# A change to a kernel

A Trainium2 kernel in raw Bass. Each change is traced through the code before it is run; then its result is given, and at the end why.

## The inputs

The reference program's inputs, by name, type and shape:

~~~text
x: float32 [4, 256, 256]
itok_BxS_13_99985: int32 [4, 256]
ctx_2048: float32 [4, 256, 256]
L0_ffn_Wg: float32 [8, 256]
L0_ffn_W1: float32 [8, 176, 256]
L0_ffn_W2: float32 [8, 176, 256]
L0_ffn_W3: float32 [8, 256, 176]
~~~

## The kernel

This version passes the check below.

~~~python
from contextlib import ExitStack
import concourse.bass as bass
from concourse import mybir
from concourse.alu_op_type import AluOpType as ALU
F32 = mybir.dt.float32
F32R = mybir.dt.float32r
I32 = mybir.dt.int32
U32 = mybir.dt.uint32
ACT = mybir.ActivationFunctionType
P = 128
TOKENS, D = 1024, 256
TILES = TOKENS // P
HALF_TILES = TILES // 2
HALF = HALF_TILES * P
KD = D // P
VOCAB, EXPERTS1, FF1 = 12500, 4, 256
EXPERTS2, FF2 = 8, 176
CHUNKS = (EXPERTS1 * FF1 // P, EXPERTS2 * FF2 // P)
ROWS = (P // EXPERTS1, P // EXPERTS2)
UPS = (1, 2)
UP_COLS = tuple(n * KD * P for n in UPS)
PIECE = tuple(n + D for n in UP_COLS)
LAG = 2
EPS = 1e-5
RING = 8
WARM = (4, 4)
RSQRT_SEED = 0x5F3759DF - 0x400000 - 2**31
NEWTON_STEPS = 3
PER_EXPERT = VOCAB // EXPERTS1
STEPS = [(b, h, c) for b in range(2) for h in range(2) for c in range(CHUNKS[b])]
FIRST = {(b, h): STEPS.index((b, h, 0)) for b in range(2) for h in range(2)}
LAST = {(b, h): FIRST[b, h] + CHUNKS[b] - 1 for b in range(2) for h in range(2)}
NSTEPS = len(STEPS)
SPLIT_AT = {q: (0, q + 2) for q in range(CHUNKS[0] - 2)}
SPLIT_AT |= {FIRST[0, 1] + 2 * c: (1, c) for c in range(4)}
SPLIT_AT |= {FIRST[1, 0] + c - 4: (1, c) for c in range(4, CHUNKS[1])}
C_IDENT, C_IOTA = 0, P
CONSTS = P + EXPERTS2
def ffn_moe(nc, x, token_ids, weights1, weights2, router, consts, out):
    x_v = x.rearrange("(p t) d -> p t d", t=TILES)
    out_v = out.rearrange("(p t) d -> p t d", t=TILES)
    ctx = ExitStack()
    with ctx:
        def sb(name, shape, dt=F32):
            return ctx.enter_context(nc.sbuf_tensor(name, shape, dt))
        def sem(name):
            return ctx.enter_context(nc.semaphore(name))
        x_sb = sb("x_sb", [P, TILES, D])
        x2_sb = sb("x2_sb", [P, TILES, D])
        norm = sb("norm", [P, HALF_TILES, D])
        out_sb = x_sb
        ids_sb = sb("ids_sb", [P, TILES], I32)
        consts_sb = sb("consts_sb", [P, CONSTS])
        router_raw = sb("router_raw", [P, KD, EXPERTS2])
        router_hl = sb("router_hl", [P, KD, 2, EXPERTS2], F32R)
        raw = sb("raw", [P, RING, PIECE[1]])
        w_hi = (sb("w_hi1", [P, CHUNKS[0], PIECE[0]], F32R), sb("w_hi2", [P, CHUNKS[1], PIECE[1]], F32R))
        w_lo = (sb("w_lo1", [P, CHUNKS[0], PIECE[0]], F32R), sb("w_lo2", [P, CHUNKS[1], PIECE[1]], F32R))
        hT_hi = sb("hT_hi", [P, 2, KD, HALF], F32R)
        hT_lo = sb("hT_lo", [P, 2, KD, HALF], F32R)
        gate = sb("gate", [P, 2, HALF])
        gate_rows = sb("gate_rows", [P, TILES, P])
        silu = sb("silu", [P, 2, HALF])
        gated = sb("gated", [P, 2, HALF])
        act = sb("act", [P, 2, HALF])
        act_hi = sb("act_hi", [P, 2, HALF], F32R)
        act_lo = sb("act_lo", [P, 2, HALF], F32R)
        reached = sb("reached", [P, EXPERTS1 + 1, TILES])
        one_hot = sb("one_hot", [P, EXPERTS1, TILES])
        stats = sb("stats", [P, TILES, 6])
        mv = sb("mv", [P, HALF_TILES, 2])
        var = sb("var", [P, HALF_TILES])
        seed = sb("seed", [P, HALF_TILES], I32)
        rstd = sb("rstd", [P, HALF_TILES])
        newton = sb("newton", [P, HALF_TILES])
        score_part = sb("score_part", [P, HALF_TILES, EXPERTS2])
        score = sb("score", [P, HALF_TILES, EXPERTS2])
        top = sb("top", [P, HALF_TILES, 8])
        top_i = sb("top_i", [P, HALF_TILES, 8], U32)
        gap = sb("gap", [P, HALF_TILES])
        th = sb("th", [P, HALF_TILES])
        prob = sb("prob", [P, 2, HALF_TILES])
        pick = sb("pick", [P, 2, HALF_TILES, EXPERTS2])
        w_tok = sb("w_tok", [P, HALF_TILES, EXPERTS2])
        z = [ctx.enter_context(nc.psum_tensor(f"z{i}", [P, HALF], F32)) for i in range(4)]
        y = [[ctx.enter_context(nc.psum_tensor(f"y{h}{i}", [P, 2 * D], F32)) for i in range(2)] for h in range(2)]
        x_in = [sem(f"x_in{i}") for i in range(TILES // 2)]
        ids_in, consts_in, router_in = sem("ids_in"), sem("consts_in"), sem("router_in")
        w_in = [[sem(f"w_in{b}_{c}") for c in range(CHUNKS[b])] for b in range(2)]
        w_hi_done, w_lo_pool, w_lo_vector = sem("w_hi_done"), sem("w_lo_pool"), sem("w_lo_vector")
        router_split = sem("router_split")
        pool_chain, dve_chain = sem("pool_chain"), sem("dve_chain")
        gate_rows_done = sem("gate_rows_done")
        gate_T, gate_done = sem("gate_T"), sem("gate_done")
        norm_done, norm_T, hT_hi_done, hT_lo_done = sem("norm_done"), sem("norm_T"), sem("hT_hi_done"), sem("hT_lo_done")
        scored, gap_done, th_done = sem("scored"), sem("gap_done"), sem("th_done")
        up_done, silu_done, gated_done, act_done = sem("up_done"), sem("silu_done"), sem("gated_done"), sem("act_done")
        act_hi_done, act_lo_done, down_done = sem("act_hi_done"), sem("act_lo_done"), sem("down_done")
        y_read, out_ready, stored = sem("y_read"), sem("out_ready"), sem("stored")
        block = ctx.enter_context(nc.Block())
        ident = consts_sb[:, C_IDENT:C_IDENT + P]
        iota = consts_sb[:, C_IOTA:C_IOTA + EXPERTS2]
        def piece_no(b, c):
            return b * CHUNKS[0] + c + 1
        def lo_by_vector(b, c):
            return b == 0 and c % 2 == 1
        def wait_lo(engine, b, c):
            if lo_by_vector(b, c):
                engine.wait_ge(w_lo_vector, c // 2 + 1)
            elif b == 0:
                engine.wait_ge(w_lo_pool, c // 2 + 1)
            else:
                engine.wait_ge(w_lo_pool, CHUNKS[0] // 2 + c + 1)
        def raw_piece(b, c):
            return raw[:, (piece_no(b, c) - 1) % RING, 0:PIECE[b]]
        def ln_no(b, h):
            return 2 * b + h
        def gate_bank(b, h):
            return y[1][h] if b == 0 else y[h][0]
        def tiles_of(h):
            return range(h * HALF_TILES, (h + 1) * HALF_TILES)
        @block.sync
        def _(sp):
            def load_piece(b, c):
                if piece_no(b, c) > RING:
                    n = piece_no(b, c) - RING - 1
                    wait_lo(sp, *((0, n) if n < CHUNKS[0] else (1, n - CHUNKS[0])))
                sp.dma_start(raw_piece(b, c), (weights1, weights2)[b][:, c, :]).then_inc(w_in[b][c], 16)
            def load_x(i):
                sp.dma_start(x_sb[:, 2 * i:2 * i + 2, :], x_v[:, 2 * i:2 * i + 2, :]).then_inc(x_in[i], 16)
            load_x(0)
            load_x(1)
            sp.dma_start(consts_sb[:], consts).then_inc(consts_in, 16)
            sp.dma_start(ids_sb[:], token_ids).then_inc(ids_in, 16)
            for c in range(3):
                load_piece(0, c)
            load_x(2)
            load_x(3)
            for c in range(3, CHUNKS[0]):
                load_piece(0, c)
            sp.dma_start(router_raw[:], router).then_inc(router_in, 16)
            for c in range(CHUNKS[1]):
                load_piece(1, c)
            for n in range(4):
                sp.wait_ge(out_ready, n + 1)
                sp.dma_start(out_v[:, 2 * n:2 * n + 2, :], out_sb[:, 2 * n:2 * n + 2, :]).then_inc(stored, 16)
            sp.wait_ge(stored, 64)
        @block.gpsimd
        def _(pool):
            def weight_lo(b, c):
                pool.wait_ge(w_hi_done, piece_no(b, c))
                nc.gpsimd.tensor_tensor(w_lo[b][:, c, :], raw_piece(b, c), w_hi[b][:, c, :].bitcast(F32),
                                        ALU.subtract).then_inc(w_lo_pool, 1)
            nc.gpsimd.memset(reached[:, 0, :], 1.0).then_inc(pool_chain, 1)
            nc.gpsimd.memset(reached[:, EXPERTS1, :], 0.0).then_inc(pool_chain, 1)
            pool.wait_ge(ids_in, 16)
            for e in range(1, EXPERTS1):
                nc.gpsimd.tensor_scalar(reached[:, e, :], ids_sb[:], float(e * PER_EXPERT), None, ALU.is_ge)\
                    .then_inc(pool_chain, 1)
            pool.wait_ge(pool_chain, EXPERTS1 + 1)
            nc.gpsimd.tensor_tensor(one_hot[:], reached[:, 0:EXPERTS1, :], reached[:, 1:, :], ALU.subtract)\
                .then_inc(pool_chain, 1)
            weight_lo(0, 0)
            pool.wait_ge(pool_chain, EXPERTS1 + 2)
            for h in range(2):
                t0 = h * HALF_TILES
                rows = gate_rows[:, t0:t0 + HALF_TILES, :].rearrange("p t (e r) -> p t e r", r=ROWS[0])
                picks = one_hot[:, :, t0:t0 + HALF_TILES].rearrange("p e t -> p t e").unsqueeze(3)
                nc.gpsimd.tensor_copy(rows, picks.to_broadcast([P, HALF_TILES, EXPERTS1, ROWS[0]]))\
                    .then_inc(gate_rows_done, 1)
            for q, (b, h, c) in enumerate(STEPS):
                if b == 0:
                    pool.wait_ge(silu_done, q + 1)
                    if q >= 2:
                        pool.wait_ge(act_done, q - 1)
                    if c == 0:
                        pool.wait_ge(gate_done, ln_no(b, h) + 1)
                    nc.gpsimd.tensor_tensor(gated[:, q % 2, :], silu[:, q % 2, :], gate[:, h, :], ALU.mult)\
                        .then_inc(gated_done, 1)
                if q in SPLIT_AT and not lo_by_vector(*SPLIT_AT[q]):
                    weight_lo(*SPLIT_AT[q])
        @block.scalar
        def _(act_e):
            def weight_hi(b, c):
                act_e.wait_ge(w_in[b][c], 16)
                nc.scalar.copy(w_hi[b][:, c, :], raw_piece(b, c)).then_inc(w_hi_done, 1)
            def tokens_hi(b, h):
                for k in range(KD):
                    act_e.wait_ge(norm_T, KD * ln_no(b, h) + k + 1)
                    if b == 1 and k == 0:
                        act_e.wait_ge(up_done, LAST[0, h] + 1)
                    nc.scalar.copy(hT_hi[:, h, k, :], y[h][k][:]).then_inc(hT_hi_done, 1)
            def gates_out(b, h):
                act_e.wait_ge(gate_T, ln_no(b, h) + 1)
                if b == 1:
                    act_e.wait_ge(gated_done, LAST[0, h] + 1)
                nc.scalar.copy(gate[:, h, :], gate_bank(b, h)[:]).then_inc(gate_done, 1)
            def round_act(q):
                act_e.wait_ge(act_done, q + 1)
                if q >= 2:
                    act_e.wait_ge(down_done, q - 1)
                nc.scalar.copy(act_hi[:, q % 2, :], act[:, q % 2, :]).then_inc(act_hi_done, 1)
            nc.scalar.preload_act_table(ACT.Silu)
            weight_hi(0, 0)
            weight_hi(0, 1)
            tokens_hi(0, 0)
            gates_out(0, 0)
            gates_out(0, 1)
            for q, (b, h, c) in enumerate(STEPS):
                act_e.wait_ge(up_done, q + 1)
                if q >= 2:
                    act_e.wait_ge(act_done, q - 1)
                nc.scalar.activation(silu[:, q % 2, :], z[2 * (q % 2)][:], ACT.Silu).then_inc(silu_done, 1)
                if q >= 1:
                    round_act(q - 1)
                if (b, h, c) == (0, 0, 3):
                    act_e.wait_ge(router_in, 16)
                    nc.scalar.copy(router_hl[:, :, 0, :], router_raw[:]).then_inc(router_split, 1)
                if (b, h, c) == (0, 0, 4):
                    tokens_hi(0, 1)
                for hh in range(2):
                    q0 = LAST[0, hh] + 1
                    if q == q0 + 5:
                        tokens_hi(1, hh)
                    if q == q0 + 6:
                        act_e.wait_ge(gap_done, hh + 1)
                        nc.scalar.activation(th[:], gap[:], ACT.Tanh, scale=0.5).then_inc(th_done, 1)
                    if q == q0 + 8:
                        gates_out(1, hh)
                if q in SPLIT_AT:
                    weight_hi(*SPLIT_AT[q])
            round_act(NSTEPS - 1)
        @block.vector
        def _(dve):
            chain = [0]
            def link(ins):
                chain[0] += 1
                ins.then_inc(dve_chain, 1)
                dve.wait_ge(dve_chain, chain[0])
            def statistics(h, src):
                tiles = tiles_of(h)
                for t in tiles:
                    if src is x_sb and t % 2 == 0:
                        dve.wait_ge(x_in[t // 2], 16)
                    last = nc.vector.bn_stats(stats[:, t, :], src[:, t, :])
                link(last)
                for i, t in enumerate(tiles):
                    last = nc.vector.bn_aggr(mv[:, i, :], stats[:, t, :])
                link(last)
            def inverse_deviation():
                link(nc.vector.tensor_scalar(var[:], mv[:, :, 1], EPS, 0.5, ALU.add, ALU.mult))
                link(nc.vector.tensor_scalar(seed[:], var[:].bitcast(I32), 1, None, ALU.logical_shift_right))
                link(nc.vector.tensor_scalar(rstd[:].bitcast(I32), seed[:], -1.0, float(RSQRT_SEED), ALU.mult, ALU.add))
                for _ in range(NEWTON_STEPS):
                    link(nc.vector.tensor_tensor(newton[:], rstd[:], rstd[:], ALU.mult))
                    link(nc.vector.tensor_tensor(newton[:], newton[:], var[:], ALU.mult))
                    link(nc.vector.scalar_tensor_tensor(rstd[:], newton[:], 1.5, rstd[:], ALU.subtract, ALU.mult))
            def normalise(b, h, src):
                if ln_no(b, h):
                    dve.wait_ge(norm_T, KD * ln_no(b, h))
                for i, t in enumerate(tiles_of(h)):
                    nc.vector.tensor_scalar(norm[:, i, :], src[:, t, :], mv[:, i, 0:1], rstd[:, i:i + 1],
                                            ALU.subtract, ALU.mult).then_inc(norm_done, 1)
            def tokens_lo(b, h):
                for k in range(KD):
                    dve.wait_ge(hT_hi_done, KD * ln_no(b, h) + k + 1)
                    nc.vector.tensor_tensor(hT_lo[:, h, k, :], y[h][k][:], hT_hi[:, h, k, :].bitcast(F32),
                                            ALU.subtract).then_inc(hT_lo_done, 1)
            def add_block(b, h, src, dst, done):
                dve.wait_ge(down_done, LAST[b, h] + 1)
                for i in range(2):
                    t = h * HALF_TILES + 2 * i
                    ins = nc.vector.tensor_tensor(dst[:, t:t + 2, :].rearrange("p t d -> p (t d)"), y[h][i][:],
                                                  src[:, t:t + 2, :].rearrange("p t d -> p (t d)"), ALU.add)
                    ins.then_inc(done, 1)
            def best_two(h):
                dve.wait_ge(scored, h + 1)
                sc = y[h][0][:, 0:HALF_TILES * 2 * EXPERTS2].rearrange("p (t a e) -> p t a e", a=2, e=EXPERTS2)
                link(nc.vector.tensor_copy(score_part[:], sc[:, :, 1, :]))
                link(nc.vector.tensor_tensor(score[:], sc[:, :, 0, :], score_part[:], ALU.add))
                for i in range(HALF_TILES):
                    last = nc.vector.max(top[:, i, :], score[:, i, :])
                link(last)
                for i in range(HALF_TILES):
                    last = nc.vector.max_index(top_i[:, i, :], top[:, i, :], score[:, i, :])
                link(last)
                nc.vector.tensor_tensor(gap[:], top[:, :, 1], top[:, :, 0], ALU.subtract).then_inc(gap_done, 1)
                for j in range(2):
                    last = nc.vector.tensor_tensor(
                        pick[:, j, :, :], iota.unsqueeze(1).to_broadcast([P, HALF_TILES, EXPERTS2]),
                        top_i[:, :, j:j + 1].to_broadcast([P, HALF_TILES, EXPERTS2]), ALU.is_equal)
                link(last)
            def softmax_gates(h):
                dve.wait_ge(th_done, h + 1)
                for j, s in enumerate((-0.5, 0.5)):
                    last = nc.vector.tensor_scalar(prob[:, j, :], th[:], s, 0.5, ALU.mult, ALU.add)
                link(last)
                for j in range(2):
                    last = nc.vector.tensor_tensor(
                        pick[:, j, :, :], pick[:, j, :, :],
                        prob[:, j, :].unsqueeze(2).to_broadcast([P, HALF_TILES, EXPERTS2]), ALU.mult)
                link(last)
                link(nc.vector.tensor_tensor(w_tok[:], pick[:, 0, :, :], pick[:, 1, :, :], ALU.add))
                for i, t in enumerate(tiles_of(h)):
                    nc.vector.tensor_copy(gate_rows[:, t, :].rearrange("p (e r) -> p e r", r=ROWS[1]),
                                          w_tok[:, i, :].unsqueeze(2).to_broadcast([P, EXPERTS2, ROWS[1]]))\
                        .then_inc(gate_rows_done, 1)
            def act_low(q):
                dve.wait_ge(act_hi_done, q + 1)
                if q >= 2:
                    dve.wait_ge(down_done, q - 1)
                nc.vector.tensor_tensor(act_lo[:, q % 2, :], act[:, q % 2, :], act_hi[:, q % 2, :].bitcast(F32),
                                        ALU.subtract).then_inc(act_lo_done, 1)
            def weight_lo(b, c):
                dve.wait_ge(w_hi_done, piece_no(b, c))
                nc.vector.tensor_tensor(w_lo[b][:, c, :], raw_piece(b, c), w_hi[b][:, c, :].bitcast(F32),
                                        ALU.subtract).then_inc(w_lo_vector, 1)
            statistics(0, x_sb)
            inverse_deviation()
            normalise(0, 0, x_sb)
            tokens_lo(0, 0)
            weight_lo(0, 1)
            for q, (b, h, c) in enumerate(STEPS):
                if b == 1:
                    dve.wait_ge(up_done, q + 1)
                    if c == 0:
                        dve.wait_ge(gate_done, ln_no(b, h) + 1)
                    nc.vector.tensor_tensor(gated[:, q % 2, :], gate[:, h, :], z[2 * (q % 2) + 1][:], ALU.mult)\
                        .then_inc(gated_done, 1)
                if q >= 1:
                    act_low(q - 1)
                dve.wait_ge(gated_done, q + 1)
                if b == 0:
                    nc.vector.tensor_tensor(act[:, q % 2, :], gated[:, q % 2, :], z[2 * (q % 2)][:], ALU.mult)\
                        .then_inc(act_done, 1)
                else:
                    dve.wait_ge(silu_done, q + 1)
                    nc.vector.tensor_tensor(act[:, q % 2, :], gated[:, q % 2, :], silu[:, q % 2, :], ALU.mult)\
                        .then_inc(act_done, 1)
                if q in SPLIT_AT and lo_by_vector(*SPLIT_AT[q]):
                    weight_lo(*SPLIT_AT[q])
                if q == 3:
                    dve.wait_ge(router_split, 1)
                    nc.vector.tensor_tensor(router_hl[:, :, 1, :], router_raw[:], router_hl[:, :, 0, :].bitcast(F32),
                                            ALU.subtract).then_inc(router_split, 1)
                if q == 1:
                    statistics(1, x_sb)
                if q == 2:
                    inverse_deviation()
                if q == 3:
                    normalise(0, 1, x_sb)
                if q == 4:
                    tokens_lo(0, 1)
                for hh in range(2):
                    q0 = LAST[0, hh] + 1
                    if q == q0 + 2:
                        add_block(0, hh, x_sb, x2_sb, y_read)
                    if q == q0 + 3:
                        dve.wait_ge(y_read, 2 * hh + 2)
                        statistics(hh, x2_sb)
                    if q == q0 + 4:
                        inverse_deviation()
                        normalise(1, hh, x2_sb)
                    if q == q0 + 5:
                        tokens_lo(1, hh)
                    if q == q0 + 6:
                        best_two(hh)
                    if q == q0 + 7:
                        softmax_gates(hh)
                if q == LAST[1, 0] + 3:
                    add_block(1, 0, x2_sb, out_sb, out_ready)
            act_low(NSTEPS - 1)
            add_block(1, 1, x2_sb, out_sb, out_ready)
        @block.tensor
        def _(pe):
            def transpose_gates(b, h, bank):
                for i, t in enumerate(tiles_of(h)):
                    pe.wait_ge(gate_rows_done, h + 1 if b == 0 else 2 + t + 1)
                    last = nc.tensor.transpose(bank[:, i * P:(i + 1) * P], gate_rows[:, t, :], ident)
                last.then_inc(gate_T, 1)
            def transpose_tokens(b, h):
                for k in range(KD):
                    for i in range(HALF_TILES):
                        pe.wait_ge(norm_done, HALF_TILES * ln_no(b, h) + i + 1)
                        last = nc.tensor.transpose(y[h][k][:, i * P:(i + 1) * P], norm[:, i, k * P:(k + 1) * P], ident)
                    last.then_inc(norm_T, 1)
            def route_scores(h):
                pe.wait_ge(hT_lo_done, KD * ln_no(1, h) + KD)
                pe.wait_ge(router_split, 2)
                for i in range(HALF_TILES):
                    cols = slice(i * P, (i + 1) * P)
                    o = y[h][0][:, i * 2 * EXPERTS2:(i + 1) * 2 * EXPERTS2]
                    for j, k in enumerate((0, 1)):
                        if k == KD - 1:
                            for kk in range(KD):
                                nc.tensor.matmul(o[:, 0:EXPERTS2], hT_lo[:, h, kk, cols], router_hl[:, kk, 0, :],
                                                 start=False, stop=False)
                        last = nc.tensor.matmul(o, hT_hi[:, h, k, cols],
                                                router_hl[:, k, :, :].rearrange("p a e -> p (a e)"),
                                                start=(k == 0), stop=(k == KD - 1))
                last.then_inc(scored, 1)
            def up(q):
                b, h, c = STEPS[q]
                wait_lo(pe, b, c)
                if c == 0:
                    pe.wait_ge(hT_lo_done, KD * ln_no(b, h) + KD)
                if q >= 2:
                    pe.wait_ge(act_done, q - 1)
                for m in range(UPS[b]):
                    bank = z[2 * (q % 2) + m]
                    for k in range(KD):
                        cols = slice((m * KD + k) * P, (m * KD + k + 1) * P)
                        nc.tensor.matmul(bank[:], w_lo[b][:, c, cols], hT_hi[:, h, k, :], start=(k == 0), stop=False)
                        nc.tensor.matmul(bank[:], w_hi[b][:, c, cols], hT_lo[:, h, k, :], start=False, stop=False)
                        last = nc.tensor.matmul(bank[:], w_hi[b][:, c, cols], hT_hi[:, h, k, :], start=False,
                                                stop=(k == KD - 1))
                last.then_inc(up_done, 1)
            def down(q):
                b, h, c = STEPS[q]
                pe.wait_ge(act_lo_done, q + 1)
                wd = slice(UP_COLS[b], PIECE[b])
                for i in range(HALF_TILES):
                    rows = slice(i * P, (i + 1) * P)
                    o = y[h][i // 2][:, (i % 2) * D:(i % 2 + 1) * D]
                    first = c == 0 and i % 2 == 0
                    for j, (a, w) in enumerate(((act_lo, w_hi), (act_hi, w_lo), (act_hi, w_hi))):
                        last = nc.tensor.matmul(o, a[:, q % 2, rows], w[b][:, c, wd], start=(first and j == 0),
                                                stop=(c == CHUNKS[b] - 1 and j == 2), skip_group_check=True)
                last.then_inc(down_done, 1)
            def warm(n):
                pe.wait_ge(w_hi_done, 1)
                for _ in range(n):
                    nc.tensor.matmul(z[3][:], w_hi[0][:, 0, 0:P], w_hi[0][:, 0, 0:HALF], start=True, stop=True)
            pe.wait_ge(consts_in, 16)
            warm(WARM[0])
            transpose_tokens(0, 0)
            warm(WARM[1])
            transpose_gates(0, 0, gate_bank(0, 0))
            for q in range(NSTEPS + LAG):
                if q < NSTEPS:
                    up(q)
                if q == 0:
                    transpose_gates(0, 1, gate_bank(0, 1))
                if q == 4:
                    pe.wait_ge(gate_done, 2)
                    transpose_tokens(0, 1)
                for hh in range(2):
                    q0 = LAST[0, hh] + 1
                    if q == q0 + 5:
                        pe.wait_ge(y_read, 2 * hh + 2)
                        transpose_tokens(1, hh)
                    if q == q0 + 6:
                        route_scores(hh)
                    if q == q0 + 8:
                        transpose_gates(1, hh, gate_bank(1, hh))
                if q >= LAG:
                    b, h, c = STEPS[q - LAG]
                    if c == 0:
                        if b == 0:
                            pe.wait_ge(hT_lo_done, KD * ln_no(0, h) + KD)
                        else:
                            pe.wait_ge(gate_done, ln_no(1, h) + 1)
                    down(q - LAG)
def kernel(x, itok_BxS_13_99985, ctx_2048, L0_ffn_Wg, L0_ffn_W1, L0_ffn_W2, L0_ffn_W3):
    import numpy as np
    import concourse.bacc as bacc
    from concourse.bass_utils import run_bass_kernel_spmd
    c1, c2 = CHUNKS
    ctx = np.asarray(ctx_2048)
    up1 = ctx.reshape(EXPERTS1, c1, ROWS[0], KD, P).transpose(4, 1, 3, 0, 2).reshape(P, c1, KD * P)
    down1 = ctx.reshape(EXPERTS1, D, c1, ROWS[0]).transpose(0, 3, 2, 1).reshape(P, c1, D)
    ups2 = [np.asarray(w).reshape(EXPERTS2, c2, ROWS[1], KD, P).transpose(4, 1, 3, 0, 2).reshape(P, c2, KD * P)
            for w in (L0_ffn_W1, L0_ffn_W2)]
    down2 = np.asarray(L0_ffn_W3).reshape(EXPERTS2, D, c2, ROWS[1]).transpose(0, 3, 2, 1).reshape(P, c2, D)
    consts = np.zeros((P, CONSTS), np.float32)
    consts[:, C_IDENT:C_IDENT + P] = np.eye(P)
    consts[:, C_IOTA:] = np.arange(EXPERTS2)
    arrays = {
        "x_dram": np.ascontiguousarray(np.asarray(x).reshape(TOKENS, D)),
        "token_ids_dram": np.ascontiguousarray(np.asarray(itok_BxS_13_99985).reshape(P, TILES)),
        "weights1_dram": np.ascontiguousarray(np.concatenate([up1, down1], axis=2)),
        "weights2_dram": np.ascontiguousarray(np.concatenate([*ups2, down2], axis=2)),
        "router_dram": np.ascontiguousarray(np.asarray(L0_ffn_Wg).reshape(EXPERTS2, KD, P).transpose(2, 1, 0)),
        "consts_dram": consts,
    }
    nc = bacc.Bacc("TRN2", target_bir_lowering=False, num_devices=1)
    ins = [nc.dram_tensor(n, a.shape, mybir.dt.from_np(a.dtype), kind="ExternalInput").ap() for n, a in arrays.items()]
    out = nc.dram_tensor("out_dram", (TOKENS, D), F32, kind="ExternalOutput").ap()
    ffn_moe(nc, *ins, out)
    r = run_bass_kernel_spmd(nc, [arrays], core_ids=[0])
    return r.results[0]["out_dram"].reshape(np.asarray(x).shape)
~~~

## The check

Each version is built for the chip and then run in the instruction-level simulator with its race detector on. The run must end, and the outputs must be finite and agree with the reference within bounds. A version can fail by a data race, a semaphore race, a deadlock, NaN or inf, wrong values, a read of memory that it has not written, or a refusal by the build. The simulator fills memory that was never written with NaN and refuses most reads of bytes that still belong to an earlier tile. The race detector takes semaphore waits and drains, with what follows from them, as order. Queue order serves between TensorE's matmuls and transposes, except in the row-tile case below; on another engine it does not order a compute instruction's write after an earlier compute instruction's read, whatever the distance. It also counts as data races, when nothing orders them, two engines on one PSUM bank and 32-partition quadrant, reads included; two matmuls from different row tiles of one tiling mode into one bank and quadrant; and two Pool instructions in which different Q7 cores both read or both write the same 16 partitions, the cores being counted from each operand's start partition. A wait on an engine's compute instruction covers its earlier compute instructions. Most reads of SBUF or PSUM bytes last written under another tensor's name are refused, padding included.

## Change 1, to the kernel above

~~~diff
--- before.py
+++ after.py
@@ -249,12 +249,7 @@
                 link(last)
             def inverse_deviation():
                 link(nc.vector.tensor_scalar(var[:], mv[:, :, 1], EPS, 0.5, ALU.add, ALU.mult))
-                link(nc.vector.tensor_scalar(seed[:], var[:].bitcast(I32), 1, None, ALU.logical_shift_right))
-                link(nc.vector.tensor_scalar(rstd[:].bitcast(I32), seed[:], -1.0, float(RSQRT_SEED), ALU.mult, ALU.add))
-                for _ in range(NEWTON_STEPS):
-                    link(nc.vector.tensor_tensor(newton[:], rstd[:], rstd[:], ALU.mult))
-                    link(nc.vector.tensor_tensor(newton[:], newton[:], var[:], ALU.mult))
-                    link(nc.vector.scalar_tensor_tensor(rstd[:], newton[:], 1.5, rstd[:], ALU.subtract, ALU.mult))
+                link(nc.gpsimd.tensor_tensor(rstd[:], var[:], newton[:], ALU.pow))
             def normalise(b, h, src):
                 if ln_no(b, h):
                     dve.wait_ge(norm_T, KD * ln_no(b, h))
~~~

### Trace

1. The diff has one hunk, in `inverse_deviation()` inside the `@block.vector` body.
   - Removed: the shift, the seed arithmetic and three Newton rounds. These are eleven linked DVE instructions that write `seed`, `rstd` and `newton`.
   - Added: `link(nc.gpsimd.tensor_tensor(rstd[:], var[:], newton[:], ALU.pow))`. It is a Pool instruction that reads `var` and `newton` ([128,4] F32), writes `rstd` and increments `dve_chain`.
   - The first line, which writes `var`, stays.

2. Counts on `dve_chain`. `link` adds 1 to `chain[0]`, attaches `then_inc(dve_chain, 1)` and makes DVE wait for that value. In the first call, `statistics(0, x_sb)` brings it to 2, the `var` line to 3 and the pow to 4. DVE therefore sits at `dve.wait_ge(dve_chain, 4)` until the Pool instruction completes. Before the change the same function ended at 2 + 3 + 9 = 14. The counter is computed, so no constant is stale.

3. Where does the Pool instruction stand in Pool's program? The `@block.gpsimd` body comes earlier in the text and emits all of Pool's own work. The pow is emitted later, while the vector body is traced. If it goes to Pool's stream, it follows the whole loop `for q, (b, h, c) in enumerate(STEPS)`. If it goes to a block that only DVE enters, Pool does not reach it at all. The Trainium skill (Architecture: The Big Picture) states that each engine has its own instruction stream and program counter, so DVE arriving at that point does not make Pool run it.

4. Can Pool finish its loop first?
   - Its preamble needs `ids_in` and its own `pool_chain` (5, then 6). `weight_lo(0, 0)` needs `w_hi_done` ≥ 1, which ACT gives from `weight_hi(0, 0)`. All of that passes.
   - At q=0, b=0, it meets `pool.wait_ge(silu_done, 1)`.
   - ACT increments `silu_done` after `act_e.wait_ge(up_done, 1)`, and before that it needs `tokens_hi(0, 0)`, which waits for `norm_T` ≥ 1.
   - PE produces `norm_T` in `transpose_tokens(0, 0)`, behind `pe.wait_ge(norm_done, 1)`.
   - `norm_done` comes from `normalise(0, 0, x_sb)`, which DVE issues after `inverse_deviation()`.

   The circle is: DVE waits for pow, pow stands behind Pool's q=0, q=0 waits for `silu_done`, that for `norm_T`, that for `norm_done`, and that for DVE. No increment comes from outside it: `norm_done` has one producer and `silu_done` one producer.

5. Middle and last trips: the later calls at q == 2 and q == q0 + 4 are not reached, since the first call never returns from its wait. With Pool's loop of 8+8+11+11 = 38 steps (`CHUNKS` = 8 and 11), the four pow instructions would come only after the last one.

6. Who writes `newton`? Only the removed lines did. No other line names it as an output, so an executed pow would read unwritten bytes (NaN fill). Its value is also meant as an exponent, and nothing sets -0.5. This is a certain fault once the instruction runs, but step 4 shows it does not run first.

7. Is `var` ordered for Pool? The wait after the `var` line is on DVE; Pool has no wait on `dve_chain` before pow. That would be a cross-engine race if pow ran at once. Where it stands at the tail of Pool's stream, earlier Pool waits would have to be met first, and those depend on DVE.

8. Values: `var` holds (variance + EPS) × 0.5, the form suited to the Newton round. Even an exponent of -0.5 would give a result √2 too large, so the scale would be off too.

9. Legality: all three operands are SBUF F32 [128,4], and GpSimd has SBUF ports and may write there. The Trainium skill does not say whether Pool's `tensor_tensor` takes `pow`, nor whether the builder accepts a Pool instruction traced inside another engine's body. A refusal stays possible but no printed line shows it.

10. Weighing: the wait cycle of step 4 holds on every schedule and stops the run at the first LayerNorm, before `newton` is read. The unwritten read of step 6 ranks second, met only if the pow could be executed; a build refusal ranks behind on evidence. The forecast is a deadlock.

Verdict before the run: it deadlocks (chance of passing: 2 in 100).

### Result

The version deadlocked.

~~~text
DeadlockException: Deadlock detected!
simulate(): machine quiescent with 58 timeline(s) still parked — deadlock:
  core 0 I-114: parked on SemWait { wait: SyncWait { sync_type: semaphore, id: 143, ant_name: Some("silu_done"), wait_mode: sem_ge_imm, wait_value: Some(1), wait_reg: None }, receive_overhead_ns: 8 }
  core 0 I-197: parked on SemWait { wait: SyncWait { sync_type: semaphore, id: 136, ant_name: Some("norm_T"), wait_mode: sem_ge_imm, wait_value: Some(1), wait_reg: None }, receive_overhead_ns: 8 }
  core 0 I-506: parked on SemWait { wait: SyncWait { sync_type: semaphore, id: 131, ant_name: Some("dve_chain"), wait_mode: sem_ge_imm, wait_value: Some(4), wait_reg: None }, receive_overhead_ns: 7 }
[cut]
~~~

## Trying a fix

Step 4's circle: I-114 is Pool at `silu_done` 1, I-197 ACT at `norm_T` 1, I-506 DVE at `dve_chain` 4; the rest is cut. Pool must issue each pow inside its own program, after `var`. Steps 6 and 8 also need -0.5 in `newton` and an unhalved `var`.

~~~diff
--- before.py
+++ after.py
@@ -95,4 +95,5 @@
         norm_done, norm_T, hT_hi_done, hT_lo_done = sem("norm_done"), sem("norm_T"), sem("hT_hi_done"), sem("hT_lo_done")
         scored, gap_done, th_done = sem("scored"), sem("gap_done"), sem("th_done")
+        var_done, rstd_done = sem("var_done"), sem("rstd_done")
         up_done, silu_done, gated_done, act_done = sem("up_done"), sem("silu_done"), sem("gated_done"), sem("act_done")
         act_hi_done, act_lo_done, down_done = sem("act_hi_done"), sem("act_lo_done"), sem("down_done")
@@ -152,4 +153,9 @@
                 nc.gpsimd.tensor_tensor(w_lo[b][:, c, :], raw_piece(b, c), w_hi[b][:, c, :].bitcast(F32),
                                         ALU.subtract).then_inc(w_lo_pool, 1)
+            def inverse_root(n):
+                pool.wait_ge(var_done, n)
+                nc.gpsimd.tensor_tensor(rstd[:], var[:], newton[:], ALU.pow).then_inc(rstd_done, 1)
+            root_at = {2: 2, LAST[0, 0] + 5: 3, LAST[0, 1] + 5: 4}
+            nc.gpsimd.memset(newton[:], -0.5)
             nc.gpsimd.memset(reached[:, 0, :], 1.0).then_inc(pool_chain, 1)
             nc.gpsimd.memset(reached[:, EXPERTS1, :], 0.0).then_inc(pool_chain, 1)
@@ -161,4 +167,5 @@
             nc.gpsimd.tensor_tensor(one_hot[:], reached[:, 0:EXPERTS1, :], reached[:, 1:, :], ALU.subtract)\
                 .then_inc(pool_chain, 1)
+            inverse_root(1)
             weight_lo(0, 0)
             pool.wait_ge(pool_chain, EXPERTS1 + 2)
@@ -180,4 +187,6 @@
                 if q in SPLIT_AT and not lo_by_vector(*SPLIT_AT[q]):
                     weight_lo(*SPLIT_AT[q])
+                if q in root_at:
+                    inverse_root(root_at[q])
         @block.scalar
         def _(act_e):
@@ -248,7 +257,9 @@
                     last = nc.vector.bn_aggr(mv[:, i, :], stats[:, t, :])
                 link(last)
+            roots = [0]
             def inverse_deviation():
-                link(nc.vector.tensor_scalar(var[:], mv[:, :, 1], EPS, 0.5, ALU.add, ALU.mult))
-                link(nc.gpsimd.tensor_tensor(rstd[:], var[:], newton[:], ALU.pow))
+                roots[0] += 1
+                nc.vector.tensor_scalar(var[:], mv[:, :, 1], EPS, None, ALU.add).then_inc(var_done, 1)
+                dve.wait_ge(rstd_done, roots[0])
             def normalise(b, h, src):
                 if ln_no(b, h):
~~~

Pool issues the four pows before its loop and after its work of q = 2, 12 and 20, where DVE calls `inverse_deviation()`. None of the Pool work in front needs the awaited `rstd`. `var_done` and `rstd_done` order both directions, and the `pool_chain` wait covers the memset of `newton`. The risks are a missed cycle at q = 12 or 20 and Pool's `pow`, which has not yet run. Both weigh little. Chance of passing: 86 in 100.

The patched version passed the check.

The run confirms that the four pows, issued from Pool's own body with `newton` at -0.5 and `var` unhalved, end in agreement; the patched version was not run on a chip. It cures the fault and keeps pow on Pool. DVE's wait at q = 2, 12 and 20 also spans the `weight_lo` that Pool issues in front. No run tested a hunk alone. `seed`, `RSQRT_SEED` and `NEWTON_STEPS` are left unused and could go.

## Why change 1 failed

The rule is in the code and in the Trainium skill (Architecture: The Big Picture): each engine runs its own stream, synchronised by semaphores. Before the change each `link` in `inverse_deviation()` made DVE wait for a DVE instruction already issued, so its increment was always on the way. A chip would likely hang too, since its engines would meet the same waits (not run).

The trace in hindsight. The forecast was right. Step 4 decided it, with step 2's count; both hold. Step 3 left open whether pow lands behind the loop or in a block Pool never enters; the result does not settle that, and either deadlocks. Step 9's doubt is settled: the failing version built, and the patched version runs `ALU.pow` on Pool. Step 6's unwritten `newton` was never reached; the patched version fills it by a memset that Pool's `pool_chain` ≥ 5 covers. It also adds the wait that step 7 found missing, through `var_done`, and drops step 8's factor of 0.5.

To carry over. When one instruction moves to another engine but keeps its place in the first engine's body, find where it falls in the new engine's program, and check that the waits ahead of it there need nothing that the engine now waiting for it does only after that wait. They may depend on what that engine did earlier.
